# A change to a kernel

A Trainium2 kernel in raw Bass. Each change is traced through the code before it is run; then its result is given, and at the end why.

## The inputs

The reference program's inputs, by name, type and shape:

~~~text
x: float32 [128, 64, 128]
adj: int32 [128, 64, 64]
L0_gnn_W: float32 [128, 128]
L0_gnn_a_src: float32 [128]
L0_gnn_a_dst: float32 [128]
L0_ffn_Wr: float32 [128, 8]
L0_ffn_br: float32 [8]
L0_ffn_ln_g: float32 [8, 128]
L0_ffn_ln_b: float32 [8, 128]
L0_ffn_W1: float32 [8, 128, 512]
L0_ffn_b1: float32 [8, 512]
L0_ffn_W2: float32 [8, 512, 128]
L0_ffn_b2: float32 [8, 128]
L1_gnn_W: float32 [128, 128]
L1_gnn_a: float32 [256, 1]
L1_ffn_gate_w: float32 [128, 8]
L1_ffn_gate_b: float32 [8]
L1_ffn_W1: float32 [8, 128, 256]
L1_ffn_b1: float32 [8, 256]
L1_ffn_W2: float32 [8, 256, 128]
L1_ffn_b2: float32 [8, 128]
~~~

## The kernel

This version passes the check below. Parts that the changes do not touch are left out, as marked.

~~~python
from contextlib import ExitStack
import concourse.bass as bass
from concourse import mybir
ALU = mybir.AluOpType
ACT = mybir.ActivationFunctionType
AX_X = mybir.AxisListType.X
F32 = mybir.dt.float32
F16 = mybir.dt.float16
BF16 = mybir.dt.bfloat16
I32 = mybir.dt.int32
U32 = mybir.dt.uint32
P = 128
D = 128
NODES = 64
N_TOK = 128 * NODES
TILES = 8
BLK = TILES * P
NBLK = N_TOK // BLK
NE = 8
TOP = 2
GRP = 256
GT = GRP // P
NG = 72
CAP = N_TOK + GRP
SPARE = NG * GRP - N_TOK * TOP
ROWS = NE * CAP + SPARE
ROW_W = D + 2
NO_TOKEN = 4 * N_TOK
AHEAD = 4
TURNS = NG // AHEAD - 1
EPS = 1e-5
S_X, S_W, S_H = 1024.0, 64.0, 32.0
HID = [512, 256]
MASKED = [-1.0e9, -9.0e15]
BIG = 3.0e38
C_ID, C_TRI, C_REV, C_TOK, C_BASE, C_G, C_END = 0, 128, 256, 320, 328, 336, 336 + NG
class Chain:
    def __init__(self, eng, sem):
        self.eng, self.sem, self.base, self.k = eng, sem, 0, 0
    def did(self, ins):
        ins.then_inc(self.sem, 1)
        self.k += 1
    def wait(self):
        self.eng.wait_ge(self.sem, self.base + self.k)
    def loop(self, i, first, per):
        self.start = self.base + self.k
        self.base, self.k = self.start + (i - first) * per, 0
    def looped(self, turns, per):
        assert self.k == per, ("signals of a turn", self.k)
        self.base, self.k = self.start + turns * per, 0
def wait_past(eng, sem, value):
    if not (isinstance(value, int) and value <= 0):
        eng.wait_ge(sem, value)
class LayerSems:
    def __init__(self, sem, sems, L):
        self.x_in, self.x_done = sems(f"x_in{L}"), sems(f"x_done{L}")
        self.ve, self.rs = sems(f"ve{L}", 3), sems(f"rs{L}", 3)
        self.xn_ready, self.xT_ps, self.xT_sb = sem(f"xn_ready{L}"), sem(f"xT_ps{L}"), sem(f"xT_sb{L}")
        self.e_ps, self.e_copied, self.e_ready = sem(f"e_ps{L}"), sem(f"e_copied{L}"), sem(f"e_ready{L}")
        self.hs_ps, self.hs_sb = sem(f"hs_ps{L}"), sem(f"hs_sb{L}")
        self.E_sb, self.ET_ps, self.ET_sb = sem(f"E_sb{L}"), sem(f"ET_ps{L}"), sem(f"ET_sb{L}")
        self.att_ps, self.rinv_ready, self.hp_ready = sem(f"att_ps{L}"), sem(f"rinv_ready{L}"), sem(f"hp_ready{L}")
        self.xt_ready, self.xtT_ps, self.xtT_sb = sem(f"xt_ready{L}"), sem(f"xtT_ps{L}"), sem(f"xtT_sb{L}")
        self.lg_done, self.rx_ready, self.rexp = sem(f"lg_done{L}"), sem(f"rx_ready{L}"), sem(f"rexp{L}")
        self.hot_ready, self.rank_done = sem(f"hot_ready{L}"), sem(f"rank_done{L}")
        self.slots_ready, self.x1w_ready = sem(f"slots_ready{L}"), sem(f"x1w_ready{L}")
        self.scattered, self.stored = sems(f"scattered{L}"), sems(f"stored{L}")
        self.tables, self.pads_out = sem(f"tables{L}"), sem(f"pads_out{L}")
        self.g_loaded, self.y_out = sems(f"g_loaded{L}_", AHEAD), sems(f"y_out{L}_", AHEAD)
        self.gT_ps, self.gT_sb = sem(f"gT_ps{L}"), sem(f"gT_sb{L}")
        self.h_ps, self.act_done, self.h_split = sem(f"h_ps{L}"), sem(f"act_done{L}"), sem(f"h_split{L}")
        self.y_done, self.y_ready, self.dst_done = sem(f"y_done{L}"), sem(f"y_ready{L}"), sem(f"dst_done{L}")
DVE_SIGNALS = [86, 74]
ACT_CHAIN_BASE = [0, 3 * NBLK]
def gnn_moe_kernel(nc, x, adj, gW0, a_src, a_dst, Wr0, br0, ln_g, ln_b, W1_0, b1_0, W2_0, b2_0,
                   gW1, a_1, Wr1, br1, W1_1, b1_1, W2_1, b2_1, consts, out):
    NC = [h // P for h in HID]
    row_buf = [nc.dram_tensor(f"row_buf{L}", [ROWS, ROW_W], F32, kind="Internal").ap() for L in range(2)]
    x1_buf = [nc.dram_tensor(f"x1_buf{L}", [N_TOK, ROW_W], F32, kind="Internal").ap() for L in range(2)]
    y_buf = [nc.dram_tensor(f"y_buf{L}", [TOP * N_TOK, D], F32, kind="Internal").ap() for L in range(2)]
    Wr, br, b2 = [Wr0, Wr1], [br0, br1], [b2_0, b2_1]
    W1, W2 = [W1_0, W1_1], [W2_0, W2_1]
    with ExitStack() as ctx:
        def sb(name, shape, dt=F32):
            return ctx.enter_context(nc.sbuf_tensor(name, shape, dt))
        def sem(name):
            return ctx.enter_context(nc.semaphore(name))
        def sems(name, n=2):
            return [sem(f"{name}{k}") for k in range(n)]
        cst = sb("cst", [P, C_END])
        ident = cst[:, C_ID:C_ID + P]
        ident16 = sb("ident16", [P, P], F16)
        tri16 = sb("tri16", [P, P], BF16)
        ones16 = sb("ones16", [P, P], BF16)
# ... lines 95 to 147 left out
        cnt, ng_e, one8, cum = (sb(n, [P, NE]) for n in ("cnt", "ng_e", "one8", "cum"))
        cnt_i, end_i = sb("cnt_i", [P, NE], I32), sb("end_i", [P, NE], I32)
        past = sb("past", [P, NG, NE])
        past_n = sb("past_n", [P, NG, NE])
        grp_e, grp_b, grp_c, grp_r = (sb(n, [P, NG]) for n in ("grp_e", "grp_b", "grp_c", "grp_r"))
        grp_ei, grp_ri = sb("grp_ei", [P, NG], I32), sb("grp_ri", [P, NG], I32)
        g_in = [sb(f"g_in{k}", [P, GT, ROW_W]) for k in range(AHEAD)]
        g_xT = [sb(f"g_xT{q}", [P, 2, GRP], F16) for q in range(2)]
        g_act = [sb(f"g_act{q}", [P, 4, GRP]) for q in range(2)]
        g_h = [sb(f"g_h{q}", [P, 2, 4, GRP], F16) for q in range(2)]
        g_y = [sb(f"g_y{k}", [P, GT, D]) for k in range(AHEAD)]
        g_k = sb("g_k", [P, GT])
        g_dst = [sb(f"g_dst{k}", [P, GT], U32) for k in range(AHEAD)]
        bank = [ctx.enter_context(nc.psum_tensor(f"bank{k}", [P, 512], F32)) for k in range(8)]
        lg_ps = bank[7][:, 0:TILES * NE]
        rank_ps = bank[7][:, 64:64 + TILES * NE]
        tot_ps = bank[7][:, 128:128 + NE]
        sum_ps = bank[7][:, 384:384 + TILES]
        cst_in, vec_in, gw_in, rt_in = sem("cst_in"), sem("vec_in"), sem("gw_in"), sem("rt_in")
        stage_in, stage_used = sem("stage_in"), sem("stage_used")
        set_ready, vecT_ps, vec_ready, set_ps, set_sb, ttl_ps = (
            sem("set_ready"), sem("vecT_ps"), sem("vec_ready"), sem("set_ps"), sem("set_sb"), sem("ttl_ps"))
        dve_chain, act_chain = sem("dve_chain"), sem("act_chain")
        bw_ps, pool_turns = sem("bw_ps"), sem("pool_turns")
        spare_out = sem("spare_out")
        w_ready = sems("w_ready")
        out_st = sems("out_st")
        fin_done, fin_in = sem("fin_done"), sems("fin_in")
        SL = []
        for L in range(2):
            s = LayerSems(sem, sems, L)
            SL.append(s)
        block = ctx.enter_context(nc.Block())
        def table_values(eng, table, g, n, top):
            at = table[0:1, g:g + n] if isinstance(g, int) else table[0:1, bass.ds(g, n)]
            return nc.values_load_multi_w_load_instructions(at, engines=[eng], min_val=0, max_val=top)[1]
        per = 2
# ... lines 185 to 187 left out
        def _(sp):
# ... lines 189 to 197 left out
            def load(L, n, q):
                s = SL[L]
                if L == 0:
                    sp.dma_start(xin[q][:, :, 0:D], tok3(x, n)).then_inc(s.x_in[q], 16)
                else:
                    sp.dma_start(xin[q][:, :, :], tok3(x1_buf[0], n)).then_inc(s.x_in[q], 16)
                    for k in range(TOP):
                        sp.dma_start(yin[q][:, k, :, :], y_buf[0][bass.ds(n * BLK + k * N_TOK, BLK), :].rearrange(
                            "(t p) w -> p t w", p=P)).then_inc(s.x_in[q], 16)
                sp.dma_start(adj_in[q][:, :, :], tok3(adj, n)).then_inc(s.x_in[q], 16)
            def store(L, n, q):
                sp.wait_ge(SL[L].x1w_ready, n + 1)
                sp.dma_start(tok3(x1_buf[L], n), x1w[q][:, :, :]).then_inc(SL[L].stored[q], 16)
            def blocks(L):
# ... lines 212 to 224 left out
                def load_stage(m):
                    k = 2 * L + m
                    if k:
                        sp.wait_ge(stage_used, k)
                    src, width = stages[m]
                    sp.dma_start(w_stage[:, 0:width].rearrange("p (a b) -> p a b", a=src.shape[1]), src).then_inc(stage_in, 16)
# ... lines 231 to 240 left out
            def groups(L):
                s = SL[L]
                for q in range(2):
                    sp.wait_ge(s.scattered[q], 16 * TOP * TILES * NBLK // 2)
                sp.wait_ge(s.tables, 1)
                for e in range(NE):
                    end = sp.value_load(end_i[0:1, e:e + 1], min_val=0, max_val=NE * CAP - GRP)
                    sp.dma_start(row_buf[L][bass.ds(end, GRP), :].rearrange("(t p) w -> p t w", p=P),
                                 pad_row[:, :].unsqueeze(1).to_broadcast([P, GT, ROW_W])).then_inc(s.pads_out, 16)
                sp.wait_ge(s.pads_out, 16 * NE)
                if L == 0:
                    sp.wait_ge(spare_out, 32)
                def load_group(g, k):
                    r = sp.value_load(grp_ri[0:1, bass.ds(g, 1)], min_val=0, max_val=ROWS - GRP)
                    sp.dma_start(g_in[k][:, :, :], row_buf[L][bass.ds(r, GRP), :].rearrange("(t p) w -> p t w", p=P)
                                 ).then_inc(s.g_loaded[k], 16)
                for k in range(AHEAD):
                    load_group(k, k)
                with sp.Fori(0, TURNS) as i:
                    for k in range(AHEAD):
                        g = AHEAD * i + k
                        sp.wait_ge(s.gT_ps, g + 1)
                        sp.wait_ge(s.dst_done, g + 1)
                        load_group(g + AHEAD, k)
            def all_written(L):
                for k in range(AHEAD):
                    sp.wait_ge(SL[L].y_out[k], 16 * GT * NG // AHEAD)
                for q in range(2):
                    sp.wait_ge(SL[L].stored[q], 16 * NBLK // 2)
            blocks(0)
            groups(0)
            all_written(0)
# ... lines 273 to 275 left out
            def load_last(n, q):
                sp.dma_start(xin[q][:, :, :], tok3(x1_buf[1], n)).then_inc(fin_in[q], 16)
                for k in range(TOP):
                    sp.dma_start(yin[q][:, k, :, :], y_buf[1][bass.ds(n * BLK + k * N_TOK, BLK), :].rearrange(
                        "(t p) w -> p t w", p=P)).then_inc(fin_in[q], 16)
            def store_last(n, q):
                sp.wait_ge(fin_done, n + 1)
                sp.dma_start(tok3(out, n), xin[q][:, :, 0:D]).then_inc(out_st[q], 16)
            for n in range(2):
                load_last(n, n)
            with sp.Fori(0, NBLK // per - 1) as i:
                for q in range(2):
                    n = per * i + q
# ... lines 289 to 296 left out
        def _(pool):
            for L in range(2):
                s = SL[L]
                with pool.Fori(0, NBLK // per) as i:
                    for q in range(2):
                        pool.wait_ge(s.slots_ready, per * i + q + 1)
                        pool.sem_inc(pool_turns, 1)
                        for k in range(TOP):
                            for t in range(TILES):
                                pool.indirect_dma_start(
                                    row_buf[L][:, :], bass.IndirectOffsetOnAxis(ap=slot[q][:, k, t:t + 1], axis=0),
                                    pay[q][:, t, :], None).then_inc(s.scattered[q], 16)
                with pool.Fori(0, NG // AHEAD) as i:
                    for k in range(AHEAD):
                        pool.wait_ge(s.y_ready, AHEAD * i + k + 1)
                        pool.wait_ge(s.dst_done, AHEAD * i + k + 1)
                        pool.sem_inc(pool_turns, 1)
                        for t in range(GT):
                            pool.indirect_dma_start(
                                y_buf[L][:, :], bass.IndirectOffsetOnAxis(ap=g_dst[k][:, t:t + 1], axis=0),
                                g_y[k][:, t, :], None, bounds_check=TOP * N_TOK - 1, oob_is_err=False
                            ).then_inc(s.y_out[k], 16)
        @block.tensor
        def _(pe):
            pe.wait_ge(vec_in, 16 * 7)
            pe.wait_ge(cst_in, 16)
            nc.tensor.transpose(bank[0][:, 0:68], vec_rows[:, :], ident[0:68, 0:68]).then_inc(vecT_ps, 1)
            pe.wait_ge(gw_in, 32)
            for L in range(2):
                last = nc.tensor.transpose(bank[1][:, L * P:(L + 1) * P], gw[L][:, :], ident)
            last.then_inc(set_ps, 1)
            pe.wait_ge(vec_ready, 1)
            for k in range(4):
                lhsT = gw[0] if k < 2 else gwT[1]
                last = nc.tensor.matmul(bank[2][:, k * NODES:(k + 1) * NODES], lhsT[:, :], att_vec[:, k, :],
                                        start=True, stop=True)
            last.then_inc(ttl_ps, 1)
            pe.wait_ge(set_sb, 1)
            pe.wait_ge(rt_in, 16 * 6)
            def transpose_tiles(src):
                for t in range(TILES):
                    last = nc.tensor.transpose(bank[t // 4][:, (t % 4) * P:(t % 4 + 1) * P], src[:, t, :], ident)
                return last
            def block_step(L, n):
                s = SL[L]
                w_h = gwT[0] if L == 0 else gw[1]
                pe.wait_ge(s.xn_ready, n + 1)
                transpose_tiles(xn).then_inc(s.xT_ps, 1)
                pe.wait_ge(s.xT_sb, n + 1)
                halves = xnT[:, :, :].rearrange("p t (g j) -> p t g j", g=2)
                for g in range(2):
                    nc.tensor.matmul(bank[2][g * NODES:(g + 1) * NODES, :], to_score[:, 2 * L + 1, :], halves[:, :, g, :],
                                     start=True, stop=False, skip_group_check=True)
                for t in range(TILES):
                    last = nc.tensor.matmul(bank[2][:, t * NODES:(t + 1) * NODES], xnT[:, t, :], to_score[:, 2 * L, :],
                                            start=False, stop=(t == TILES - 1), skip_group_check=True)
                last.then_inc(s.e_ps, 1)
                for t in range(TILES):
                    last = nc.tensor.matmul(bank[3 + t // 4][:, (t % 4) * P:(t % 4 + 1) * P], xnT[:, t, :], w_h[:, :],
                                            start=True, stop=True)
                last.then_inc(s.hs_ps, 1)
                pe.wait_ge(s.E_sb, n + 1)
                transpose_tiles(pair_e).then_inc(s.ET_ps, 1)
                pe.wait_ge(s.hs_sb, n + 1)
                pe.wait_ge(s.ET_sb, n + 1)
                for t in range(TILES):
                    nc.tensor.matmul(bank[5 + t // 4][:, (t % 4) * P:(t % 4 + 1) * P], pair_eT[:, t, :], h_sb[:, t, :],
                                     start=True, stop=True)
                    last = nc.tensor.matmul(sum_ps[:, t:t + 1], pair_eT[:, t, :], ones[:, :], start=True, stop=True)
                last.then_inc(s.att_ps, 1)
                pe.wait_ge(s.xt_ready, n + 1)
                transpose_tiles(xn).then_inc(s.xtT_ps, 1)
                pe.wait_ge(s.xtT_sb, n + 1)
                for t in range(TILES):
                    last = nc.tensor.matmul(lg_ps[:, t * NE:(t + 1) * NE], xnT[:, t, :], wr[L][:, :], start=True, stop=True)
                last.then_inc(s.lg_done, 1)
                pe.wait_ge(s.hot_ready, n + 1)
                hot_v = hot_any[:, :, :].rearrange("p t e -> p (t e)")
                nc.tensor.matmul(rank_ps, tri16[:, :], hot_v, start=True, stop=False, skip_group_check=True)
                for d in range(1, TILES):
                    nc.tensor.matmul(rank_ps[:, d * NE:], ones16[:, :], hot_v[:, 0:(TILES - d) * NE],
                                     start=False, stop=(d == TILES - 1), skip_group_check=True)
                for t in range(TILES):
                    last = nc.tensor.matmul(tot_ps, ones16[:, :], hot_v[:, t * NE:(t + 1) * NE],
                                            start=(t == 0), stop=(t == TILES - 1), skip_group_check=True)
                last.then_inc(s.rank_done, 1)
            def groups(L):
                s = SL[L]
                x_ps = [bank[b][:, 0:GRP].bitcast(F16).rearrange("p (h n) -> p h n", h=2) for b in (4, 7)]
                def to_feature_rows(k, turn):
                    q, turn = k % 2, turn + k // AHEAD
                    pe.wait_ge(s.g_loaded[k % AHEAD], 16 * (turn + 1))
                    rows16 = g_in[k % AHEAD][:, :, :].bitcast(F16)
                    for hl in range(2):
                        for t in range(GT):
                            last = nc.tensor.transpose(x_ps[q][:, hl, t * P:(t + 1) * P],
                                                       rows16[:, t, hl * D:(hl + 1) * D], ident16[:, :])
                    last.then_inc(s.gT_ps, 1)
                def experts(g, n):
                    return table_values(mybir.EngineType.PE, grp_ei, g, n, NE - 1)
                def up(g, q, e):
                    pe.wait_ge(s.gT_sb, g + 1)
                    w = w1[L][:, :, :, :].rearrange("p e a h -> p (e a h)")
                    for c in range(NC[L]):
                        dst = bank[2 * q + c // 2][:, (c % 2) * GRP:(c % 2 + 1) * GRP]
                        for m, (wp, xp) in enumerate(((0, 0), (0, 1), (1, 0))):
                            last = nc.tensor.matmul(dst, w[:, bass.ds(e * (2 * HID[L]) + (wp * HID[L] + c * P), P)],
                                                    g_xT[q][:, xp, :], start=(m == 0), stop=(m == 2))
                        if c % 2:
                            last.then_inc(s.h_ps, 1)
                def down(g, q, e):
                    w = w2[L][:, :, :, :, :].rearrange("p e c a d -> p (e c a d)")
                    pe.wait_ge(s.h_split, (NC[L] // 2) * (g + 1))
                    for t in range(GT):
                        m = 0
                        for c in range(NC[L]):
                            for wp, hp in ((0, 0), (0, 1), (1, 0)):
                                last = nc.tensor.matmul(
                                    bank[5 + q][:, t * D:(t + 1) * D], g_h[q][:, hp, c, t * P:(t + 1) * P],
                                    w[:, bass.ds(e * (2 * HID[L]) + (2 * c + wp) * D, D)],
                                    start=(m == 0), stop=(m == 3 * NC[L] - 1))
                                m += 1
                    last.then_inc(s.y_done, 1)
                pe.wait_ge(s.tables, 1)
                pe.wait_ge(w_ready[L], 1)
                to_feature_rows(0, 0)
                to_feature_rows(1, 0)
                up(0, 0, experts(0, 1)[0])
                def step(g, k, turn, e, e_next):
                    if e_next is not None:
                        if not (turn is TURNS and k > 1):
                            to_feature_rows(k + 2, turn)
                        up(g + 1, (k + 1) % 2, e_next)
                    down(g, k % 2, e)
                with pe.Fori(0, TURNS) as i:
                    es = experts(AHEAD * i, AHEAD + 1)
                    for k in range(AHEAD):
                        step(AHEAD * i + k, k, i, es[k], es[k + 1])
                es = (*experts(NG - AHEAD, AHEAD), None)
                for k in range(AHEAD):
                    step(NG - AHEAD + k, k, TURNS, es[k], es[k + 1])
            for L in range(2):
                with pe.Fori(0, NBLK // per) as i:
                    for q in range(2):
                        block_step(L, per * i + q)
                if L == 0:
                    pe.wait_ge(stage_in, 16)
                    for e in range(NE):
                        for c in range(NC[0]):
                            k = e * NC[0] + c
                            last = nc.tensor.matmul(bank[0][:, k:k + 1], w_stage[:, e * HID[0] + c * P:e * HID[0] + (c + 1) * P],
                                                    vec_cols[:, V_B + e:V_B + e + 1], start=True, stop=True)
                    last.then_inc(bw_ps, 1)
                groups(L)
        @block.scalar
        def _(act):
            ch = Chain(act, act_chain)
            act.wait_ge(set_sb, 1)
            def copy_banks(b, dst):
                for k in range(2):
                    last = nc.scalar.activation(dst[:, 4 * k:4 * k + 4, :], bank[b + k][:, :].rearrange("p (t d) -> p t d", d=P),
                                                ACT.Copy)
                return last
            def rsqrt_guess(s, k, n):
                act.wait_ge(s.ve[k], n + 1)
                ch.did(nc.scalar.activation(ln_v[:, :], ve[:, :], ACT.Ln))
                ch.wait()
                nc.scalar.activation(rs0[:, :], ln_v[:, :], ACT.Exp, scale=-0.5).then_inc(s.rs[k], 1)
            def block_step(L, n):
                s = SL[L]
                rsqrt_guess(s, 0, n)
                act.wait_ge(s.xT_ps, n + 1)
                copy_banks(0, xnT).then_inc(s.xT_sb, 1)
                act.wait_ge(s.e_ps, n + 1)
                nc.scalar.activation(e_sb[:, :], bank[2][:, :], ACT.Copy).then_inc(s.e_copied, 1)
                act.wait_ge(s.hs_ps, n + 1)
                copy_banks(3, h_sb).then_inc(s.hs_sb, 1)
                act.wait_ge(s.e_ready, n + 1)
                for g in range(2):
                    r = slice(g * NODES, (g + 1) * NODES)
                    last = nc.scalar.activation(pair_e[r, :, r], e_dif[r, :].rearrange("p (t j) -> p t j", j=NODES), ACT.Exp)
                last.then_inc(s.E_sb, 1)
                act.wait_ge(s.ET_ps, n + 1)
                copy_banks(0, pair_eT).then_inc(s.ET_sb, 1)
                if L == 1:
                    act.wait_ge(s.rinv_ready, n + 1)
                    for t in range(TILES):
                        last = nc.scalar.activation(h_new[:, t, :], bank[5 + t // 4][:, (t % 4) * P:(t % 4 + 1) * P],
                                                    ACT.Relu, scale=rinv[:, t:t + 1])
                    last.then_inc(s.hp_ready, 1)
                rsqrt_guess(s, 1, n)
                act.wait_ge(s.xtT_ps, n + 1)
                copy_banks(0, xnT).then_inc(s.xtT_sb, 1)
                if L == 0:
                    rsqrt_guess(s, 2, n)
                act.wait_ge(s.rx_ready, n + 1)
                nc.scalar.activation(rex[:, :, :], rx[:, :, :], ACT.Exp).then_inc(s.rexp, 1)
            def groups(L):
                s = SL[L]
                x_ps = [bank[b][:, 0:GRP].bitcast(F16).rearrange("p (h n) -> p h n", h=2) for b in (4, 7)]
                def copy_x(g, q):
                    act.wait_ge(s.gT_ps, g + 1)
                    nc.scalar.activation(g_xT[q][:, :, :], x_ps[q], ACT.Copy).then_inc(s.gT_sb, 1)
                def gelu(g, q, e):
                    for c in range(NC[L]):
                        if c % 2 == 0:
                            act.wait_ge(s.h_ps, NC[L] // 2 * g + c // 2 + 1)
                        nc.scalar.activation(g_act[q][:, c, :], bank[2 * q + c // 2][:, (c % 2) * GRP:(c % 2 + 1) * GRP],
                                             ACT.Gelu, bias=b1_cols[L][:, bass.ds(e * NC[L] + c, 1)],
                                             scale=1.0 / (S_X * S_W)).then_inc(s.act_done, 1)
                def experts(g, n):
                    return table_values(mybir.EngineType.Activation, grp_ei, g, n, NE - 1)
                act.wait_ge(s.tables, 1)
                act.wait_ge(w_ready[L], 1)
                copy_x(0, 0)
                copy_x(1, 1)
                gelu(0, 0, experts(0, 1)[0])
                with act.Fori(0, TURNS) as i:
                    es = experts(AHEAD * i + 1, AHEAD)
                    for k in range(AHEAD):
                        copy_x(AHEAD * i + k + 2, k % 2)
                        gelu(AHEAD * i + k + 1, (k + 1) % 2, es[k])
                es = experts(NG - AHEAD + 1, AHEAD - 1)
                for k in range(AHEAD - 1):
                    if k < 2:
                        copy_x(NG - AHEAD + k + 2, k % 2)
                    gelu(NG - AHEAD + k + 1, (k + 1) % 2, es[k])
            for L in range(2):
                with act.Fori(0, NBLK // per) as i:
                    base = ACT_CHAIN_BASE[L]
                    for q in range(2):
                        ch.base, ch.k = base + (per * i + q) * (3 - L), 0
                        block_step(L, per * i + q)
                groups(L)
        @block.vector
        def _(dve):
            ch = Chain(dve, dve_chain)
            V = nc.vector
# ... lines 535 to 539 left out
            ch.wait()
            V.memset(pad_row[:, D:D + 1], float(NO_TOKEN)).then_inc(set_ready, 1)
            dve.wait_ge(cst_in, 16)
            V.tensor_copy(ident16[:, :], ident)
# ... lines 544 to 547 left out
            dve.wait_ge(vecT_ps, 1)
            ch.did(V.tensor_copy(vec_cols[:, :], bank[0][:, 0:68]))
            ch.wait()
            V.tensor_scalar(gain[:, :], vec_cols[:, V_G:V_G + NE], S_W, None, ALU.mult)
# ... lines 552 to 554 left out
            V.tensor_copy(gwT[0][:, :], bank[1][:, 0:P])
            V.tensor_copy(gwT[1][:, :], bank[1][:, P:2 * P]).then_inc(vec_ready, 1)
            dve.wait_ge(ttl_ps, 1)
            V.tensor_copy(to_score[:, :, :], bank[2][:, 0:4 * NODES].rearrange("p (k j) -> p k j", j=NODES)).then_inc(set_sb, 1)
            dve.wait_ge(set_sb, 1)
            dve.wait_ge(rt_in, 16 * 6)
            rev = cst[:, C_REV:C_REV + TILES * NE].rearrange("p (t e) -> p t e", e=NE)
            bc = lambda ap: ap.unsqueeze(2).to_broadcast([P, TILES, NE])
            def normalise(s, k, n, src, dst):
# ... lines 564 to 575 left out
                ch.wait()
                V.tensor_scalar(ve[:, :], var[:, :], 1.0 / D, EPS, ALU.mult, ALU.add).then_inc(s.ve[k], 1)
                dve.wait_ge(s.rs[k], n + 1)
                ch.did(V.tensor_tensor(nt1[:, :], rs0[:, :], rs0[:, :], ALU.mult))
# ... lines 580 to 588 left out
            def add_experts(src, y):
                for k in range(TOP):
                    for t in range(TILES):
                        last = V.scalar_tensor_tensor(src[:, t, 0:D], y[:, k, t, :], src[:, t, D + k:D + k + 1],
                                                      src[:, t, 0:D], ALU.mult, ALU.add)
                    if k == 0:
                        ch.did(last)
                        ch.wait()
                return last
            def block_step(L, i, n, q):
                s = SL[L]
                dve.wait_ge(s.x_in[q], (32 if L == 0 else 64) * (i + 1))
                src = xin[q][:, :, 0:D]
                if L == 1:
# ... lines 603 to 615 left out
                V.tensor_tensor(e_dif[:, :].rearrange("p (t j) -> p t j", j=NODES), e3,
                                e_max[:, :].unsqueeze(2).to_broadcast([P, TILES, NODES]), ALU.subtract).then_inc(s.e_ready, 1)
                dve.wait_ge(s.att_ps, n + 1)
                V.reciprocal(rinv[:, :], sum_ps).then_inc(s.rinv_ready, 1)
# ... lines 620 to 647 left out
                def first_max(val, vmax, eq, cand, cmax, k):
                    ch.wait()
                    ch.did(V.tensor_reduce(vmax[:, :], val[:, :, :], AX_X, ALU.max))
                    ch.wait()
                    ch.did(V.tensor_tensor(eq[:, :, :], val[:, :, :], bc(vmax[:, :]), ALU.is_equal))
                    ch.wait()
                    ch.did(V.tensor_tensor(cand[:, :, :], eq[:, :, :], rev, ALU.mult))
                    ch.wait()
                    ch.did(V.tensor_reduce(cmax[:, :], cand[:, :, :], AX_X, ALU.max))
                    ch.wait()
                    ch.did(V.tensor_tensor(hot[:, k, :, :], cand[:, :, :], bc(cmax[:, :]), ALU.is_equal))
# ... lines 659 to 663 left out
                ch.wait()
                V.tensor_tensor(hot_any[:, :, :], hot[:, 0, :, :], hot[:, 1, :, :], ALU.add).then_inc(s.hot_ready, 1)
                V.tensor_tensor(rx[:, :, 0:NE], lg[:, :, :], bc(l_max[:, :]), ALU.subtract)
                V.tensor_tensor(rx[:, :, NE], l_max2[:, :], l_max[:, :], ALU.subtract).then_inc(s.rx_ready, 1)
                dve.wait_ge(s.rank_done, n + 1)
                ch.did(V.tensor_tensor(pos[:, :, :], rank_ps.rearrange("p (t e) -> p t e", e=NE),
# ... lines 670 to 720 left out
            def split_weights(L):
                dve.wait_ge(stage_in, 16 * (2 * L + 1))
                if L == 0:
                    dve.wait_ge(bw_ps, 1)
                    V.tensor_tensor(b1_cols[0][:, :], bank[0][:, 0:NE * NC[0]], vec_cols[:, 0:NE * NC[0]], ALU.add)
                for part in range(2):
                    for e in range(NE):
                        st = w_stage[:, e * HID[L]:(e + 1) * HID[L]]
                        scale = gain[:, e:e + 1] if L == 0 else S_W
                        if part == 0:
                            last = V.tensor_scalar(w1[L][:, e, 0, :], st, scale, None, ALU.mult)
                        else:
                            last = V.scalar_tensor_tensor(w1[L][:, e, 1, :], st, scale, w1[L][:, e, 0, :], ALU.mult, ALU.subtract)
                    if part == 0:
                        ch.did(last)
                        ch.wait()
                last.then_inc(stage_used, 1)
                dve.wait_ge(stage_in, 16 * (2 * L + 2))
                st = w_stage[:, 0:NE * NC[L] * D].rearrange("p (ec d) -> p ec d", d=D)
                hi, lo = (w2[L][:, :, :, k, :].rearrange("p e c d -> p (e c) d") for k in range(2))
                ch.did(V.tensor_scalar(hi, st, S_W, None, ALU.mult))
                ch.wait()
                V.scalar_tensor_tensor(lo, st, S_W, hi, ALU.mult, ALU.subtract).then_inc(w_ready[L], 1)
                dve.wait_ge(w_ready[L], 1)
                V.memset(g_k[:, :], 0.0).then_inc(stage_used, 1)
            def groups(L):
                s = SL[L]
                half = NC[L] // 2
                def split(g, q):
                    part = [slice(2 * hf, 2 * hf + 2) for hf in range(half)]
                    for hf in range(half):
                        dve.wait_ge(s.act_done, NC[L] * g + 2 * hf + 2)
                        ch.did(V.tensor_scalar(g_h[q][:, 0, part[hf], :], g_act[q][:, part[hf], :], S_H, None, ALU.mult))
                    for hf in range(half):
                        if hf == 0:
                            ch.wait()
                        V.scalar_tensor_tensor(g_h[q][:, 1, part[hf], :], g_act[q][:, part[hf], :], S_H,
                                               g_h[q][:, 0, part[hf], :], ALU.mult, ALU.subtract).then_inc(s.h_split, 1)
                def experts(g, n):
                    return table_values(mybir.EngineType.DVE, grp_ei, g, n, NE - 1)
                def finish(g, k, turn, e):
                    q = k % 2
                    dve.wait_ge(s.g_loaded[k], 16 * (turn + 1))
                    wait_past(dve, s.y_out[k], 16 * GT * turn)
                    wait_past(dve, s.dst_done, g)
                    ch.did(V.tensor_scalar(g_k[:, :], g_in[k][:, :, D + 1], grp_e[:, bass.ds(g, 1)], float(N_TOK),
                                           ALU.not_equal, ALU.mult))
                    ch.wait()
                    V.tensor_tensor(g_dst[k][:, :], g_k[:, :], g_in[k][:, :, D], ALU.add).then_inc(s.dst_done, 1)
                    dve.wait_ge(s.y_done, g + 1)
                    flat = b2_bc[L][:, :, :].rearrange("p e d -> p (e d)")
                    V.scalar_tensor_tensor(g_y[k][:, :, :], bank[5 + q][:, 0:GT * D].rearrange("p (t d) -> p t d", d=D),
                                           1.0 / (S_H * S_W), flat[:, bass.ds(e * D, D)].unsqueeze(1).to_broadcast([P, GT, D]),
                                           ALU.mult, ALU.add).then_inc(s.y_ready, 1)
                split(0, 0)
                turn_signals = AHEAD * (NC[L] // 2 + 1)
                def turn(i):
                    es = experts(AHEAD * i, AHEAD)
                    for k in range(AHEAD):
                        split(AHEAD * i + k + 1, (k + 1) % 2)
                        finish(AHEAD * i + k, k, i, es[k])
                turn(0)
                with dve.Fori(1, TURNS) as i:
                    ch.loop(i, 1, turn_signals)
                    turn(i)
                ch.looped(TURNS - 1, turn_signals)
                es = experts(NG - AHEAD, AHEAD)
                for k in range(AHEAD):
                    if k < AHEAD - 1:
                        split(NG - AHEAD + k + 1, (k + 1) % 2)
                    finish(NG - AHEAD + k, k, TURNS, es[k])
            for L in range(2):
                for q in range(2):
                    block_step(L, 0, q, q)
                with dve.Fori(1, NBLK // per) as i:
                    ch.loop(i, 1, DVE_SIGNALS[L])
                    for q in range(2):
                        block_step(L, i, per * i + q, q)
                ch.looped(NBLK // per - 1, DVE_SIGNALS[L])
                if L == 0:
# ... lines 801 to 803 left out
                groups(L)
            with dve.Fori(0, NBLK // per) as i:
                ch.loop(i, 0, 2)
                for q in range(2):
# ... lines 808 to 810 left out
_INS = ['x', 'adj', 'L0_gnn_W', 'L0_gnn_a_src', 'L0_gnn_a_dst', 'L0_ffn_Wr', 'L0_ffn_br', 'L0_ffn_ln_g', 'L0_ffn_ln_b',
        'L0_ffn_W1', 'L0_ffn_b1', 'L0_ffn_W2', 'L0_ffn_b2', 'L1_gnn_W', 'L1_gnn_a', 'L1_ffn_gate_w', 'L1_ffn_gate_b',
        'L1_ffn_W1', 'L1_ffn_b1', 'L1_ffn_W2', 'L1_ffn_b2']
def kernel(**inputs):
    import numpy as _np
    import concourse.bacc as _bacc
    from concourse import mybir as _mybir
    from concourse.bass_utils import run_bass_kernel_spmd as _run
    nc = _bacc.Bacc("TRN2", target_bir_lowering=False, num_devices=1)
    arrays, args = {}, []
    for name in _INS:
# ... lines 822 to 825 left out
        args.append(nc.dram_tensor(f"in_{name}_dram", a.shape, _mybir.dt.from_np(a.dtype), kind="ExternalInput").ap())
# ... lines 827 to 829 left out
    c[:, C_REV:C_REV + TILES * NE] = _np.tile(NE - _np.arange(NE), TILES)
# ... lines 831 to 834 left out
    args.append(nc.dram_tensor("in_consts_dram", c.shape, F32, kind="ExternalInput").ap())
    args.append(nc.dram_tensor("out_0_dram", (N_TOK, D), F32, kind="ExternalOutput").ap())
# ... lines 837 to 840 left out
~~~

## The check

Each version is built for the chip and then run in the instruction-level simulator with its race detector on. The run must end, and the outputs must be finite and agree with the reference within bounds. A version can fail by a data race, a semaphore race, a deadlock, NaN or inf, wrong values, a read of memory that it has not written, or a refusal by the build. The simulator fills memory that was never written with NaN and refuses most reads of bytes that still belong to an earlier tile. The race detector takes semaphore waits and drains, with what follows from them, as order. Queue order serves between TensorE's matmuls and transposes, except in the row-tile case below; on another engine it does not order a compute instruction's write after an earlier compute instruction's read, whatever the distance. It also counts as data races, when nothing orders them, two engines on one PSUM bank and 32-partition quadrant, reads included; two matmuls from different row tiles of one tiling mode into one bank and quadrant; and two Pool instructions in which different Q7 cores both read or both write the same 16 partitions, the cores being counted from each operand's start partition. A wait on an engine's compute instruction covers its earlier compute instructions. Most reads of SBUF or PSUM bytes last written under another tensor's name are refused, padding included.

## Change 1, to the kernel above

~~~diff
--- before.py
+++ after.py
@@ -69,7 +69,7 @@
         self.g_loaded, self.y_out = sems(f"g_loaded{L}_", AHEAD), sems(f"y_out{L}_", AHEAD)
         self.gT_ps, self.gT_sb = sem(f"gT_ps{L}"), sem(f"gT_sb{L}")
         self.h_ps, self.act_done, self.h_split = sem(f"h_ps{L}"), sem(f"act_done{L}"), sem(f"h_split{L}")
-        self.y_done, self.y_ready, self.dst_done = sem(f"y_done{L}"), sem(f"y_ready{L}"), sem(f"dst_done{L}")
+        self.y_done, self.y_ready, self.placed = sem(f"y_done{L}"), sem(f"y_ready{L}"), sem(f"placed{L}")
 DVE_SIGNALS = [86, 74]
 ACT_CHAIN_BASE = [0, 3 * NBLK]
 def gnn_moe_kernel(nc, x, adj, gW0, a_src, a_dst, Wr0, br0, ln_g, ln_b, W1_0, b1_0, W2_0, b2_0,
@@ -154,9 +154,10 @@
         g_in = [sb(f"g_in{k}", [P, GT, ROW_W]) for k in range(AHEAD)]
         g_xT = [sb(f"g_xT{q}", [P, 2, GRP], F16) for q in range(2)]
         g_act = [sb(f"g_act{q}", [P, 4, GRP]) for q in range(2)]
-        g_h = [sb(f"g_h{q}", [P, 2, 4, GRP], F16) for q in range(2)]
+        g_h = [sb(f"g_h{k}", [P, 2, 4, GRP], F16) for k in range(AHEAD)]
         g_y = [sb(f"g_y{k}", [P, GT, D]) for k in range(AHEAD)]
         g_k = sb("g_k", [P, GT])
+        g_row = [sb(f"g_row{k}", [P, GT]) for k in range(AHEAD)]
         g_dst = [sb(f"g_dst{k}", [P, GT], U32) for k in range(AHEAD)]
         bank = [ctx.enter_context(nc.psum_tensor(f"bank{k}", [P, 512], F32)) for k in range(8)]
         lg_ps = bank[7][:, 0:TILES * NE]
@@ -260,7 +261,7 @@
                     for k in range(AHEAD):
                         g = AHEAD * i + k
                         sp.wait_ge(s.gT_ps, g + 1)
-                        sp.wait_ge(s.dst_done, g + 1)
+                        sp.wait_ge(s.placed, g + 1)
                         load_group(g + AHEAD, k)
             def all_written(L):
                 for k in range(AHEAD):
@@ -309,7 +310,6 @@
                 with pool.Fori(0, NG // AHEAD) as i:
                     for k in range(AHEAD):
                         pool.wait_ge(s.y_ready, AHEAD * i + k + 1)
-                        pool.wait_ge(s.dst_done, AHEAD * i + k + 1)
                         pool.sem_inc(pool_turns, 1)
                         for t in range(GT):
                             pool.indirect_dma_start(
@@ -395,6 +395,7 @@
                 def experts(g, n):
                     return table_values(mybir.EngineType.PE, grp_ei, g, n, NE - 1)
                 def up(g, q, e):
+                    wait_past(pe, s.act_done, (g - 1) * NC[L])
                     pe.wait_ge(s.gT_sb, g + 1)
                     w = w1[L][:, :, :, :].rearrange("p e a h -> p (e a h)")
                     for c in range(NC[L]):
@@ -404,37 +405,40 @@
                                                     g_xT[q][:, xp, :], start=(m == 0), stop=(m == 2))
                         if c % 2:
                             last.then_inc(s.h_ps, 1)
-                def down(g, q, e):
+                def down(g, k, e):
                     w = w2[L][:, :, :, :, :].rearrange("p e c a d -> p (e c a d)")
+                    wait_past(pe, s.y_ready, g - 1)
                     pe.wait_ge(s.h_split, (NC[L] // 2) * (g + 1))
                     for t in range(GT):
                         m = 0
                         for c in range(NC[L]):
                             for wp, hp in ((0, 0), (0, 1), (1, 0)):
                                 last = nc.tensor.matmul(
-                                    bank[5 + q][:, t * D:(t + 1) * D], g_h[q][:, hp, c, t * P:(t + 1) * P],
+                                    bank[5 + k % 2][:, t * D:(t + 1) * D], g_h[k][:, hp, c, t * P:(t + 1) * P],
                                     w[:, bass.ds(e * (2 * HID[L]) + (2 * c + wp) * D, D)],
                                     start=(m == 0), stop=(m == 3 * NC[L] - 1))
                                 m += 1
                     last.then_inc(s.y_done, 1)
                 pe.wait_ge(s.tables, 1)
                 pe.wait_ge(w_ready[L], 1)
-                to_feature_rows(0, 0)
-                to_feature_rows(1, 0)
-                up(0, 0, experts(0, 1)[0])
-                def step(g, k, turn, e, e_next):
-                    if e_next is not None:
-                        if not (turn is TURNS and k > 1):
-                            to_feature_rows(k + 2, turn)
-                        up(g + 1, (k + 1) % 2, e_next)
-                    down(g, k % 2, e)
-                with pe.Fori(0, TURNS) as i:
-                    es = experts(AHEAD * i, AHEAD + 1)
+                for k in range(3):
+                    to_feature_rows(k, 0)
+                es = experts(0, 2)
+                for k in range(2):
+                    up(k, k, es[k])
+                def turn(i, last=False):
+                    es = experts(AHEAD * i, AHEAD if last else AHEAD + 2)
                     for k in range(AHEAD):
-                        step(AHEAD * i + k, k, i, es[k], es[k + 1])
-                es = (*experts(NG - AHEAD, AHEAD), None)
-                for k in range(AHEAD):
-                    step(NG - AHEAD + k, k, TURNS, es[k], es[k + 1])
+                        g = AHEAD * i + k
+                        if not last or k + 3 < AHEAD:
+                            to_feature_rows(k + 3, i)
+                        if not last or k + 2 < AHEAD:
+                            up(g + 2, k % 2, es[k + 2])
+                        down(g, k, es[k])
+                turn(0)
+                with pe.Fori(1, TURNS) as i:
+                    turn(i)
+                turn(TURNS, last=True)
             for L in range(2):
                 with pe.Fori(0, NBLK // per) as i:
                     for q in range(2):
@@ -498,6 +502,7 @@
                     act.wait_ge(s.gT_ps, g + 1)
                     nc.scalar.activation(g_xT[q][:, :, :], x_ps[q], ACT.Copy).then_inc(s.gT_sb, 1)
                 def gelu(g, q, e):
+                    wait_past(act, s.h_split, (g - 1) * (NC[L] // 2))
                     for c in range(NC[L]):
                         if c % 2 == 0:
                             act.wait_ge(s.h_ps, NC[L] // 2 * g + c // 2 + 1)
@@ -508,19 +513,22 @@
                     return table_values(mybir.EngineType.Activation, grp_ei, g, n, NE - 1)
                 act.wait_ge(s.tables, 1)
                 act.wait_ge(w_ready[L], 1)
-                copy_x(0, 0)
-                copy_x(1, 1)
-                gelu(0, 0, experts(0, 1)[0])
+                for k in range(2):
+                    copy_x(k, k)
+                es = experts(0, 2)
+                gelu(0, 0, es[0])
+                copy_x(2, 0)
+                gelu(1, 1, es[1])
+                def turn(i, last=False):
+                    n = 2 if last else AHEAD
+                    es = experts(AHEAD * i + 2, n)
+                    for k in range(n):
+                        if not last or k == 0:
+                            copy_x(AHEAD * i + k + 3, (k + 1) % 2)
+                        gelu(AHEAD * i + k + 2, k % 2, es[k])
                 with act.Fori(0, TURNS) as i:
-                    es = experts(AHEAD * i + 1, AHEAD)
-                    for k in range(AHEAD):
-                        copy_x(AHEAD * i + k + 2, k % 2)
-                        gelu(AHEAD * i + k + 1, (k + 1) % 2, es[k])
-                es = experts(NG - AHEAD + 1, AHEAD - 1)
-                for k in range(AHEAD - 1):
-                    if k < 2:
-                        copy_x(NG - AHEAD + k + 2, k % 2)
-                    gelu(NG - AHEAD + k + 1, (k + 1) % 2, es[k])
+                    turn(i)
+                turn(TURNS, last=True)
             for L in range(2):
                 with act.Fori(0, NBLK // per) as i:
                     base = ACT_CHAIN_BASE[L]
@@ -743,52 +751,57 @@
                 V.scalar_tensor_tensor(lo, st, S_W, hi, ALU.mult, ALU.subtract).then_inc(w_ready[L], 1)
                 dve.wait_ge(w_ready[L], 1)
                 V.memset(g_k[:, :], 0.0).then_inc(stage_used, 1)
+                dve.wait_ge(stage_used, 2 * (L + 1))
             def groups(L):
                 s = SL[L]
                 half = NC[L] // 2
-                def split(g, q):
+                def place(g, k, turn):
+                    dve.wait_ge(s.g_loaded[k], 16 * (turn + 1))
+                    wait_past(dve, s.placed, g)
+                    ch.did(V.tensor_scalar(g_k[:, :], g_in[k][:, :, D + 1], grp_e[:, bass.ds(g, 1)], float(N_TOK),
+                                           ALU.not_equal, ALU.mult))
+                    ch.wait()
+                    V.tensor_tensor(g_row[k][:, :], g_k[:, :], g_in[k][:, :, D], ALU.add).then_inc(s.placed, 1)
+                def split(g, k):
                     part = [slice(2 * hf, 2 * hf + 2) for hf in range(half)]
+                    a = g_act[k % 2]
                     for hf in range(half):
                         dve.wait_ge(s.act_done, NC[L] * g + 2 * hf + 2)
-                        ch.did(V.tensor_scalar(g_h[q][:, 0, part[hf], :], g_act[q][:, part[hf], :], S_H, None, ALU.mult))
+                        ch.did(V.tensor_scalar(g_h[k][:, 0, part[hf], :], a[:, part[hf], :], S_H, None, ALU.mult))
                     for hf in range(half):
                         if hf == 0:
                             ch.wait()
-                        V.scalar_tensor_tensor(g_h[q][:, 1, part[hf], :], g_act[q][:, part[hf], :], S_H,
-                                               g_h[q][:, 0, part[hf], :], ALU.mult, ALU.subtract).then_inc(s.h_split, 1)
+                        V.scalar_tensor_tensor(g_h[k][:, 1, part[hf], :], a[:, part[hf], :], S_H,
+                                               g_h[k][:, 0, part[hf], :], ALU.mult, ALU.subtract).then_inc(s.h_split, 1)
                 def experts(g, n):
                     return table_values(mybir.EngineType.DVE, grp_ei, g, n, NE - 1)
                 def finish(g, k, turn, e):
-                    q = k % 2
-                    dve.wait_ge(s.g_loaded[k], 16 * (turn + 1))
                     wait_past(dve, s.y_out[k], 16 * GT * turn)
-                    wait_past(dve, s.dst_done, g)
-                    ch.did(V.tensor_scalar(g_k[:, :], g_in[k][:, :, D + 1], grp_e[:, bass.ds(g, 1)], float(N_TOK),
-                                           ALU.not_equal, ALU.mult))
-                    ch.wait()
-                    V.tensor_tensor(g_dst[k][:, :], g_k[:, :], g_in[k][:, :, D], ALU.add).then_inc(s.dst_done, 1)
+                    dve.wait_ge(s.placed, g + 1)
+                    V.tensor_copy(g_dst[k][:, :], g_row[k][:, :])
                     dve.wait_ge(s.y_done, g + 1)
                     flat = b2_bc[L][:, :, :].rearrange("p e d -> p (e d)")
-                    V.scalar_tensor_tensor(g_y[k][:, :, :], bank[5 + q][:, 0:GT * D].rearrange("p (t d) -> p t d", d=D),
+                    V.scalar_tensor_tensor(g_y[k][:, :, :], bank[5 + k % 2][:, 0:GT * D].rearrange("p (t d) -> p t d", d=D),
                                            1.0 / (S_H * S_W), flat[:, bass.ds(e * D, D)].unsqueeze(1).to_broadcast([P, GT, D]),
                                            ALU.mult, ALU.add).then_inc(s.y_ready, 1)
-                split(0, 0)
-                turn_signals = AHEAD * (NC[L] // 2 + 1)
-                def turn(i):
+                for k in range(2):
+                    place(k, k, 0)
+                    split(k, k)
+                turn_signals = AHEAD * (half + 1)
+                def turn(i, last=False):
                     es = experts(AHEAD * i, AHEAD)
                     for k in range(AHEAD):
-                        split(AHEAD * i + k + 1, (k + 1) % 2)
-                        finish(AHEAD * i + k, k, i, es[k])
+                        g, a = AHEAD * i + k, (k + 2) % AHEAD
+                        if not last or k + 2 < AHEAD:
+                            place(g + 2, a, i + (k + 2) // AHEAD)
+                            split(g + 2, a)
+                        finish(g, k, i, es[k])
                 turn(0)
                 with dve.Fori(1, TURNS) as i:
                     ch.loop(i, 1, turn_signals)
                     turn(i)
                 ch.looped(TURNS - 1, turn_signals)
-                es = experts(NG - AHEAD, AHEAD)
-                for k in range(AHEAD):
-                    if k < AHEAD - 1:
-                        split(NG - AHEAD + k + 1, (k + 1) % 2)
-                    finish(NG - AHEAD + k, k, TURNS, es[k])
+                turn(TURNS, last=True)
             for L in range(2):
                 for q in range(2):
                     block_step(L, 0, q, q)
~~~

### Trace

1. The hunks, in order.
 - `dst_done` becomes `placed`.
 - `g_h` grows from 2 to 4 buffers (slot k), and four `g_row` [P,2] F32 buffers are added.
 - SP reload waits on `placed`.
 - Pool drops its `dst_done` wait.
 - PE `up` gains a wait on `act_done`, and `down` gains one on `y_ready`.
 - The PE prologue now transposes three groups and runs two `up` calls. A turn transposes g+3, runs `up(g+2)`, then `down(g)`.
 - ACT `gelu` gains a wait on `h_split`.
 - DVE gains a wait on `stage_used`. `place` is split off from `finish`, and splits run two groups ahead.

2. Space and operands. `g_h` adds 2 x 4096 = 8192 bytes per partition and `g_row` adds 32. The other allocations are partly in left-out lines, so no total can be formed. `tensor_copy` from F32 `g_row` to U32 `g_dst` is a VectorE cast in SBUF; the old add also wrote U32 from F32. PE loads 6 table values per turn. Its last loop trip, i = 16, covers entries 64..69 of 72. ACT's loop reads up to 66..69 and its tail 70..71. All are in range.

3. `g_row`, `g_k` and `g_dst`. `place(g)` waits `placed >= g` before writing `g_k`, so the previous add has read it. For the first one, `dve.wait_ge(stage_used, 2 * (L + 1))` covers the memset: each layer adds 2, giving 2 and 4. `place(g+4)` rewrites `g_row[k]`. Its wait `placed >= g+4` is met by `place(g+3)`, issued in step g+1 after `finish(g)`'s copy, so that read is covered. `finish` waits `placed >= g+1` before the copy and `y_out[k] >= 32*turn` before overwriting `g_dst[k]`. Pool's remaining wait `y_ready >= g+1` is on an instruction after the copy, and a wait on an engine's compute instruction covers its earlier compute instructions. The removed Pool wait closes.

4. `g_in[k]`. SP reloads it after `gT_ps >= g+1` and `placed >= g+1`, which cover the transposes and both DVE readers. Closed.

5. h banks 0..3. `up(g+2)` overwrites the banks that `gelu(g)` reads. Its wait is `act_done >= (g+1)*NC`; for g = 0 in layer 0 that is 4, all of `gelu(0)`. `g_act`: `gelu(2)` waits `h_split >= 1*half = 2`, both low-half instructions of `split(0)`. In layer 1 half is 1 and the count is 1. Closed.

6. `g_h[k]`. `split(4)` writes slot 0 in DVE step 2, after `finish(0)` waited `y_done >= 1`, so `down(0)` has read it. y banks 5 and 6: `down(2)` waits `y_ready >= 1`, which is `finish(0)`. Closed.

7. Could the deeper order deadlock? PE step 0 transposes group 3, then `up(2)` needs `act_done >= 4` and `gT_sb >= 3`. ACT does copy 0, copy 1, `gelu(0)`, copy 2, `gelu(1)`, and copy 2 needs `gT_ps >= 3`, already signalled in the prologue. DVE splits 0 and 1, then waits for `gelu(2)`, which follows `up(2)`, issued before `down(0)`. `down(0)` needs only `split(0)`. For a middle trip at g = 8, `up(10)` needs `gelu(8)` and `copy_x(10)`; both depend only on PE work of step 7 or earlier and on splits up to 7. In the last turn PE does one transposition (71) and `up(70)`, `up(71)`. ACT matches with copy 71 and gelus 70, 71, and DVE with places and splits 70, 71. No cycle.

8. DVE chain count. Per step, `place` gives 1 and `split` gives half, so a turn gives 4*(half+1) = 12 or 8, equal to `turn_signals`. The prologue signals are included in the base. Closed.

9. `g_xT`. `copy_x(g+3)` waits `gT_ps >= g+4`. That transposition is issued in PE step g, after `up(g+1)` in step g-1, so the reader is covered. The prologue differs: transposition 2 precedes `up(0)`, so `gT_ps >= 3` proves nothing about `up(0)`. However, ACT runs `gelu(0, 0, es[0])` first, and its last `h_ps` wait (2 in layer 0, 1 in layer 1) covers all of `up(0)`. `copy_x(2, 0)` into `g_xT[0]` is therefore ordered.

10. `x_ps`, banks 4 and 7. In steady state the transposition of g+3 reuses the bank of g+1, and `up(g+1)` has already waited `gT_sb >= g+2`. At step 0, group 3 goes to bank 7 after `up(1)` waited `gT_sb >= 2`. Ordered.

11. Does the same hold in the prologue? The code is
 `for k in range(3): to_feature_rows(k, 0)`.
 k = 0 writes bank 4 and raises `gT_ps` to 1, k = 1 writes bank 7, and k = 2 has q = 0 and writes bank 4 again. Its only wait is `pe.wait_ge(s.g_loaded[2], 16)`. ACT's `copy_x(0, 0)` reads bank 4 after `gT_ps >= 1`, signalling `gT_sb`. The first PE wait on `gT_sb` is in `up(0)`, after all three transpositions.

12. Can `g_loaded[2]` carry that order? SP issues `load_group(k, k)` for k = 0..3 back to back, with no wait on ACT or `gT_sb`. It cannot. `tables` and `w_ready` precede the loop and say nothing of `copy_x(0)`. In the earlier code `up(0)` stood between transposition 1 and transposition 2, and its `gT_sb >= 1` wait supplied the order.

13. Effect. ACT's read of bank 4, all four quadrants, and PE's write of the same bytes are unordered. The Trainium skill's PSUM page says TensorE writing and ScalarE reading one bank and quadrant at once is a collision that the hardware does not arbitrate. The overwrite could also replace group 0's rows with group 2's before the copy. The missing order exists on every schedule and is met first in layer 0's group prologue.

14. Weighing. The slot, count and deadlock questions close. The one fault is the third prologue transposition into bank 4 against `copy_x(0)`. Wrong values are only a possible consequence; the detector should meet the unordered PSUM accesses first. The forecast is a data race.

Verdict before the run: it fails with a data race (chance of passing: 3 in 100).

### Result

The version failed with a data race.

~~~text
PsumBankConflict: PSUM bank conflict (core 0): PE WRITE(bank4) and the earlier Activation READ(bank4) both use PSUM bank 4, partitions 0-31, and nothing orders them: the earlier instruction is Activation instruction #145 and engine PE is only synchronized with Activation instructions through #144.
Prior Instruction I-4473 : ACT Activation wait:S[gT_ps0]>=1 out=[dt.float16@g_xT0_set:[[512, 128], [1, 512]]] in=[dt.float16@bank4_set:[[1024, 128], [1, 512]], 0, 1, 0] func=ActivationFunctionType.Copy  update:S[gT_sb0]++1
Current Instruction I-1470 :  PE Matmult wait:S[g_loaded0_2]>=16 out=[dt.float16@bank4_set:[[1024, 128], [1, 128]]] in=[dt.float16@ident16_set:[[128, 128], [1, 128]], dt.float16@g_in2_set:[[520, 128], [1, 128]]] start_tensor_calc=True stop_tensor_calc=True is_transpose=True tile_size=(128, 128) tile_position=(0, 0) 
~~~

## Trying a fix

Step 11 found it. PE's transposition into bank 4, waiting only `g_loaded0_2` >= 16, is group 2's. Activation #145, the bank 4 read that raises `gT_sb0`, is `copy_x(0, 0)`; PE knows Activation only through #144. Putting it between the two `up` calls restores the `gT_sb` wait.

~~~diff
--- before.py
+++ after.py
@@ -422,9 +422,10 @@
                 pe.wait_ge(s.tables, 1)
                 pe.wait_ge(w_ready[L], 1)
-                for k in range(3):
+                for k in range(2):
                     to_feature_rows(k, 0)
                 es = experts(0, 2)
-                for k in range(2):
-                    up(k, k, es[k])
+                up(0, 0, es[0])
+                to_feature_rows(2, 0)
+                up(1, 1, es[1])
                 def turn(i, last=False):
                     es = experts(AHEAD * i, AHEAD if last else AHEAD + 2)
~~~

`up(0)` waits `gT_sb >= 1`, so group 0's copy has left bank 4 before transposition 2. ACT reaches `gelu(0)` without that transposition, and `copy_x(2, 0)` then gets `gT_ps >= 3`; no cycle arises. All counts and the two-group lead stay, and no space is added. Transposition 3 still follows `up(1)`'s `gT_sb >= 2`. The remaining risk is a second fault later in the pipeline or in left-out lines; the recounted slots and banks show none. Chance of passing: 90 in 100.

The patched version passed the check.

The run confirms that the patch cures the fault in the simulator; the patched version was not run on a chip. The accumulated counts and the two-group lead of the steady turns stay. What it gives up is that in each layer's prologue, group 2's transposition can no longer be issued before `up(0)`.

## Why change 1 failed

The deciding rule is the check's: two engines on one PSUM bank and 32-partition quadrant need an order, reads included. Before the change, `up(0, ...)`, with its `pe.wait_ge(s.gT_sb, g + 1)`, stood between the transpositions of groups 1 and 2.

A chip is exposed too: the Trainium skill's PSUM page says such an overlap is not arbitrated, raises an error and gives mostly wrong read data. Not run on a chip.

The trace in hindsight. The forecast was right, by the real cause. Steps 11 and 12 decided it.

Step 2 needs one correction. It says "PE loads 6 table values per turn"; the last turn loads `AHEAD`, 4. Its loop range is right: i = 16 reads entries 64 to 69.

The simulator pass of the patched version, which keeps the changed DVE, Pool and ACT code, agrees with the closings in steps 3 to 8 and with the steady state of steps 9 and 10 for the simulator. It does not test the prologue argument of step 9, because there transposition 2 follows `up(0)`. The space total in step 2 was left open because allocations are left out; both the failing and the patched version got past the build.

To carry over. When a software pipeline is deepened, recheck the prologue separately: before a reused buffer is written a second time, find what orders that write after every reader of the first contents, since the call whose wait gave that order before, here `up`, may now come later.
